# A change to a kernel

A Trainium2 kernel in raw Bass. Each change is traced through the code before it is run; then its result is given, and at the end why.

## The inputs

From the reference program:

~~~python
kernel_name = 'mk_lm_tower_d1_tok_ids512_r4_9d927a'
~~~

The reference program's inputs, by name, type and shape:

~~~text
x: int32 [2, 2048]
L0_tok_weight: float32 [64, 128]
L0_tok_end_ids: int32 [2]
L0_attn_Wq: float32 [8, 16]
L0_attn_Wk: float32 [8, 16]
L0_attn_Wv: float32 [8, 16, 16]
L0_attn_Wm: float32 [128, 128]
L0_ffn_ln_g: float32 [128]
L0_ffn_ln_b: float32 [128]
L0_ffn_w_r: float32 [8, 128]
L0_ffn_b_r: float32 [8]
L0_ffn_W1: float32 [8, 128, 512]
L0_ffn_b1: float32 [8, 512]
L0_ffn_W2: float32 [8, 512, 128]
L0_ffn_b2: float32 [8, 128]
~~~

## The kernel

This version passes the check below. Parts that the changes do not touch are left out, as marked.

~~~python
from contextlib import ExitStack
import numpy as np
import concourse.bass as bass
from concourse import mybir
F32 = mybir.dt.float32
F32R = mybir.dt.float32r
BF16 = mybir.dt.bfloat16
I32 = mybir.dt.int32
ALU = mybir.AluOpType
ACT = mybir.ActivationFunctionType
AX = mybir.AxisListType
P = 128
B, T, D = 2, 2048, 128
SYM = 64
STATES = 3
CLS = STATES * SYM
ROWS = B * CLS
NT = ROWS // P
H, HD = 8, 16
HA = HD + 1
VB = 2 * HA
LOW = 32
KR = LOW + B * H
Q_HI, Q_LO = 2 * LOW, 3 * LOW
E, DH = 8, 512
FT = DH // P
J = T // P
EPS = 1e-5
HALF = 64
PAIRS = H // 2
ABSENT = 1e18
BANK = 512
UNITS = NT * PAIRS
HT = 2 * B
def build(nc, x, weight, end_ids, columns, wv, wm, b_r, w1, ffn_columns, b2, w2, out):
    ctx = ExitStack()
    with ctx:
        def sb(name, shape, dt=F32):
            return ctx.enter_context(nc.sbuf_tensor(name, shape, dt))
        def sem(name):
            return ctx.enter_context(nc.semaphore(name))
        ps = ctx.enter_context(nc.psum_tensor("ps", [P, 8, BANK], F32))
# ... lines 43 to 53 left out
        b1_col = ffn_cols[:, E:].rearrange("p (e t) -> p e t", e=E)
        b2_rows = sb("b2_rows", [P, E, D])
        w1_f = sb("w1_f", [P, E, DH])
        w2_f = sb("w2_f", [P, E, FT, D])
        w1_hi = sb("w1_hi", [P, E, DH], F32R)
        w1_lo = sb("w1_lo", [P, E, DH], F32R)
# ... lines 60 to 71 left out
        before = sb("before", [P, E, E])
# ... lines 73 to 93 left out
        cls_dram = nc.dram_tensor("cls_dram", [1, B * J * P], BF16).ap()
# ... lines 95 to 132 left out
        hn_t = sb("hn_t", [P, ROWS])
        hn_hi = sb("hn_hi", [P, ROWS], F32R)
        hn_lo = sb("hn_lo", [P, ROWS], F32R)
# ... lines 136 to 144 left out
        gate = sb("gate", [P, NT, E])
        acc = sb("acc", [P, NT, D])
        tab = sb("tab", [P, NT, 2, D], F32R)
        hid = prob_flat[:, 0:2 * FT * ROWS].rearrange("p (k t r) -> p k t r", k=2, t=FT)
# ... lines 149 to 152 left out
        cols_in = sem("cols_in")
        wv_in = sem("wv_in")
        small_in = sem("small_in")
        w1_in = [sem(f"w1_in{i}") for i in range(4)]
        b2_in = sem("b2_in")
        w2_in = [sem(f"w2_in{i}") for i in range(4)]
# ... lines 159 to 196 left out
        shift_ready = sem("shift_ready")
# ... lines 198 to 220 left out
        heads_ready = sem("heads_ready")
        att_done = sem("att_done")
        att_read = sem("att_read")
        h1_ready = sem("h1_ready")
# ... lines 225 to 227 left out
        hnt_ready = sem("hnt_ready")
        hn_split = sem("hn_split")
        logit_done = sem("logit_done")
        logit_read = sem("logit_read")
        gap_ready = sem("gap_ready")
        tanh_ready = sem("tanh_ready")
        w1_hi_ready = sem("w1_hi_ready")
        w1_lo_ready = sem("w1_lo_ready")
        up_done = sem("up_done")
        gelu_ready = sem("gelu_ready")
        down_done = sem("down_done")
        acc_step = sem("acc_step")
        weighed = sem("weighed")
        clsdram_out = sem("clsdram_out")
        clsall_in = sem("clsall_in")
        hot_out = sem("hot_out")
        table_ready = sem("table_ready")
        y_done = sem("y_done")
        y_hi = sem("y_hi")
# ... lines 247 to 249 left out
        BK_QUERY, BK_KEY, BK_CLS = 4, 3, 2
        DIRECT_BANKS = (0, 1)
        TURNED_BANKS = (2, 4, 5)
        NEAR_BANKS = (3, 2, 1)
        O_BANKS = (7, 6)
        CHAIN_BANKS = (3, 0, 3)
        ROUTE_BANKS = (4, 5, 4)
        TILE_COLS = (slice(0, P), slice(P, 2 * P), slice(HALF, HALF + P))
        HOT_RUN = J // 2
        HOT_STEPS = HT * J // HOT_RUN
        Y_GROUPS = B * J // 2
        OUTPUTS = [(0, 1), (1, 1)] + [(g, 2) for g in range(2, Y_GROUPS - 2, 2)] + [(Y_GROUPS - 2, 1), (Y_GROUPS - 1, 1)]
        SMALL = 3
        def heads_parts(i):
            return (1, 3, 4)[i]
        def tile(i):
            return slice(i * P, (i + 1) * P)
        def att_bank(i):
            return CHAIN_BANKS[i]
        def direct_bank(n):
            return ps[:, DIRECT_BANKS[n % 2], 0:CLS * 2]
        def turned_bank(n):
            return ps[:, TURNED_BANKS[n % 3], 0:ROWS]
        block = ctx.enter_context(nc.Block())
        @block.sync
        def _(sp):
            sp.dma_start(x_i[:], x.rearrange("b (p j) -> p b j", p=P)).then_inc(x_in, 16)
            sp.dma_start(emb[:], weight).then_inc(emb_in, 16)
            sp.dma_start(wv_rows[:], wv).then_inc(wv_in, 16)
            for i in range(4):
                sp.dma_start(w1_f[:, 2 * i:2 * i + 2, :],
                             w1[2 * i:2 * i + 2].rearrange("e d f -> d e f")).then_inc(w1_in[i], 16)
            for i in range(4):
                for e in (2 * i, 2 * i + 1):
                    sp.dma_start(w2_f[:, e], w2[e].rearrange("(t f) d -> f t d", f=P)).then_inc(w2_in[i], 16)
            sp.dma_start(b2_rows[:].rearrange("p e d -> p (e d)"), b2.to_broadcast([P, E * D])).then_inc(b2_in, 16)
            sp.wait_ge(clsrow_ready, 1)
            sp.dma_start(cls_dram.rearrange("o (k p) -> (o k) p", p=P), cls_row[:]).then_inc(clsdram_out, 16)
            sp.wait_ge(clsdram_out, 16)
            sp.dma_start(cls_all[:].rearrange("p k t -> p (k t)"),
                         cls_dram.to_broadcast([P, B * J * P])).then_inc(clsall_in, 16)
            for n, (g, size) in enumerate(OUTPUTS):
                b, j = g * 2 // J, g * 2 % J
                sp.wait_ge(y_ready, g + size)
                sp.dma_start(out[b].rearrange("(p j) d -> p j d", j=J)[:, j:j + 2 * size, :],
                             y[:, b, j:j + 2 * size, :]).then_inc(y_out, 16)
            sp.wait_ge(y_out, 16 * len(OUTPUTS))
        @block.gpsimd
        def _(pool):
            n = 0
            def step(ins):
                nonlocal n
                n += 1
                ins.then_inc(pool_step, 1)
            def settle():
                pool.wait_ge(pool_step, n)
            G = nc.gpsimd
            step(G.memset(ident[:], 0.0))
# ... lines 308 to 315 left out
            G.iota(iota_row[:], pattern=[[1, SYM]], base=0, channel_multiplier=0,
                   allow_small_or_imprecise_dtypes=True).then_inc(iota_ready, 1)
            step(G.affine_select(out=head_mask[:], in_=head_mask[:], compare_op=ALU.is_ge, fill=0.0,
                                 base=0, pattern=[[-HD, H]], channel_multiplier=1))
# ... lines 320 to 322 left out
            G.iota(iota_code[:], pattern=[[1, STATES]], base=0, channel_multiplier=0,
                   allow_small_or_imprecise_dtypes=True).then_inc(iota_ready, 1)
            step(G.memset(neg_half[:], -0.5))
            step(G.memset(batch_sel[:, 0], 1.0))
# ... lines 327 to 350 left out
            G.memset(keys_hl[Q_HI:Q_HI + H].bitcast(F32), -1.0).then_inc(key_zero, 1)
            G.memset(keys_hl[Q_LO:Q_LO + H].bitcast(F32), -1.0).then_inc(key_zero, 1)
            pool.wait_ge(key_zero, 2)
            pool.wait_ge(var_ready, 1)
            G.tensor_tensor(rstd[:, 1, 0:2], var[:, 1, 0:2], neg_half[:, 0:2], ALU.pow).then_inc(rstd_ready, 1)
            def low_w1(e):
                pool.wait_ge(w1_hi_ready, e + 1)
                G.tensor_tensor(w1_lo[:, e], w1_f[:, e], w1_hi[:, e].bitcast(F32), ALU.subtract).then_inc(w1_lo_ready, 1)
            def roots(i):
                for k in (1, 0):
                    pool.wait_ge(var3_ready, 2 * i + 2 - k)
                    G.tensor_tensor(rstd3[:, i, k:k + 1], var3[:, i, k:k + 1], neg_half[:, 0:1],
                                    ALU.pow).then_inc(rstd3_ready, 1)
            pool.wait_ge(var_ready, 2)
            G.tensor_tensor(rstd[:, 0], var[:, 0], neg_half[:], ALU.pow).then_inc(rstd_ready, 1)
            def weigh_counts():
                pool.wait_ge(values_copied, 2)
                pool.wait_ge(row_masks, 2)
                step(G.tensor_tensor(count_half[:], count[:].unsqueeze(2)
                                     .to_broadcast([P, B * STATES, 2]), half_of_row[:].unsqueeze(1)
                                     .to_broadcast([P, B * STATES, 2]), ALU.mult))
                settle()
                pool.wait_ge(value_zero, 1)
                for b in range(B):
                    G.tensor_copy(v_cnt[:, :, :, b * VB:(b + 1) * VB].rearrange("p s k (m e) -> p s k m e", m=2)[..., HD],
# ... lines 376 to 386 left out
            weigh_values(1)
            pool.wait_ge(base_coef, 1)
            for i in range(NT):
                G.tensor_scalar(u_h0[:, i], h0[:, i], base_scale[:, i:i + 1], base_shift[:, i:i + 1], ALU.mult,
                                ALU.add).then_inc(u_ready, 1)
            pool.wait_ge(side_ready, PAIRS - 1)
            pool.wait_ge(last_side, 2)
            for e in range(E):
                low_w1(e)
            for i in range(NT):
                roots(i)
        @block.scalar
        def _(act):
            act.dma_start(ends_i[:], end_ids.to_broadcast([P, 2])).then_inc(end_in, 16)
            act.dma_start(cols[:], columns).then_inc(cols_in, 16)
            for dst, src in ((wm_sb[:], wm), (br_row[:], b_r.to_broadcast([P, E])), (ffn_cols[:], ffn_columns)):
                act.dma_start(dst, src).then_inc(small_in, 16)
            act.wait_ge(ident_ready, 2)
            nc.scalar.activation(warm[:], iota_part[:], ACT.Exp, scale=-1.0)
            act.wait_ge(query_zero, 1)
            act.wait_ge(row_masks, 1)
            nc.scalar.activation(query_side[0:KR].rearrange("p (b q) -> p b q", b=B),
                                 batch_of_row[0:KR].unsqueeze(2).to_broadcast([KR, B, CLS]), ACT.Copy).then_inc(batch_rows, 1)
# ... lines 410 to 412 left out
            for n, (a, z) in enumerate(((0, 2), (2, 3))):
                act.wait_ge(h0_done, n + 1)
                nc.scalar.activation(h0[:, a:z], ps[:, BK_H0, a * D:z * D].rearrange("p (t d) -> p t d", d=D),
                                     ACT.Copy).then_inc(h0_ready, 1)
            def high_w1(e):
                act.wait_ge(w1_in[e // 2], 16)
                nc.scalar.activation(w1_hi[:, e], w1_f[:, e], ACT.Copy).then_inc(w1_hi_ready, 1)
            def squares(n):
                k, st = n // STATES, n % STATES
                act.wait_ge(turned_done, n + 1)
                nc.scalar.activation(prob[:, k, st], turned_bank(n), ACT.Square, scale=0.5).then_inc(square_ready, 1)
            def spread_near(i):
                act.wait_ge(closest_ready, PAIRS * (i + 1))
                nc.scalar.activation(near[:, i], closest[:, i].unsqueeze(2).to_broadcast([P, H, SYM]), ACT.Square,
                                     scale=0.5).then_inc(near_ready, 1)
            def exps(i, k):
                act.wait_ge(shift_ready, i * PAIRS + k + 1)
                p = prob[:, k, :, tile(i)]
                nc.scalar.activation(p, p, ACT.Exp, scale=-1.0).then_inc(prob_ready, 1)
            def turn_heads(i):
                act.wait_ge(headst_done, i + 1)
                nc.scalar.activation(heads_t[:, i], ps[:, att_bank(i), 2 * P:3 * P], ACT.Copy).then_inc(headst_ready, 1)
            def take_residual(i):
                act.wait_ge(mean_read, i + 1)
                nc.scalar.activation(h1[:, i], ps[:, att_bank(i), 3 * P:4 * P], ACT.Copy).then_inc(h1_ready, 1)
            def take_rows(i):
                act.wait_ge(hnt_done, i + 1)
                nc.scalar.activation(hn_t[:, tile(i)], ps[:, ROUTE_BANKS[i], 0:P], ACT.Identity, scale=g_col,
                                     bias=b_col).then_inc(hnt_ready, 1)
            for e in range(4):
                high_w1(e)
            act.wait_ge(xnt_ready, 1)
            nc.scalar.activation(xn_twice[:], ps[:, BK_XNT, 0:CLS].rearrange("p (s c) -> p s c", s=STATES).unsqueeze(2)
                                 .to_broadcast([P, STATES, 2, SYM]), ACT.Copy).then_inc(twice_ready, 1)
            high_w1(4)
            act.wait_ge(queryrow_done, 1)
            nc.scalar.activation(query_side[Q_HI:Q_LO + H].rearrange("p (b q) -> p b q", b=B),
                                 ps[Q_HI:Q_LO + H, BK_QUERY, 0:CLS].unsqueeze(1).to_broadcast([Q_LO + H - Q_HI, B, CLS]),
                                 ACT.Copy).then_inc(query_split, 1)
            high_w1(5)
            act.wait_ge(clsrow_done, 1)
            nc.scalar.activation(cls_row[:], ps[0:B * J, BK_CLS, 0:P], ACT.Copy).then_inc(clsrow_ready, 1)
            high_w1(6)
            high_w1(7)
            def spread_keys(h):
                act.wait_ge(key_split, 2)
                nc.scalar.activation(key_side[:, :, h], keys_hl[:].bitcast(F32), ACT.Copy,
                                     scale=head_of_row[:, h:h + 1]).then_inc(last_side, 1)
            spread_keys(H - 2)
            spread_keys(H - 1)
            act.wait_ge(cols_in, 16)
            squares(0)
            squares(1)
            act.wait_ge(count_done, 1)
            nc.scalar.activation(count[:], ps[:, BK_CNT, 256:256 + B * STATES], ACT.Copy).then_inc(values_copied, 1)
            act.wait_ge(v_done, 1)
            nc.scalar.activation(v_rows[:], ps[:, BK_QV, 0:STATES * D], ACT.Copy).then_inc(values_copied, 1)
            squares(2)
            squares(3)
            squares(4)
            spread_near(0)
            for n in range(5, 9):
                squares(n)
            spread_near(1)
            for n in range(9, 12):
                squares(n)
                exps(0, n - 9)
            exps(0, 3)
            spread_near(2)
            for k in range(PAIRS):
                exps(1, k)
            exps(2, 0)
            turn_heads(0)
            exps(2, 1)
            exps(2, 2)
            exps(2, 3)
            nc.scalar.activation(warm2[:], iota_part[:], ACT.Gelu)
            take_residual(0)
            turn_heads(1)
            take_rows(0)
            turn_heads(2)
            take_residual(1)
            take_rows(1)
            take_residual(2)
            take_rows(2)
            act.wait_ge(small_in, 16 * SMALL)
            for e in range(E):
                for f in range(FT):
                    n = e * FT + f
                    if n == 3:
                        act.wait_ge(gap_ready, 1)
                        nc.scalar.activation(pair_tanh[:], pair_gap[:], ACT.Tanh).then_inc(tanh_ready, 1)
                    act.wait_ge(up_done, n + 1)
                    if e >= 2:
                        act.wait_ge(down_done, NT * (e - 1))
                    nc.scalar.activation(hid[:, e % 2, f], ps[:, n % 4, 0:ROWS], ACT.Gelu,
                                         bias=b1_col[:, e, f:f + 1]).then_inc(gelu_ready, 1)
            for g in range(Y_GROUPS):
                act.wait_ge(y_done, g + 1)
                nc.scalar.activation(y[:, g * 2 // J, g * 2 % J:g * 2 % J + 2],
                                     ps[:, g % 8, :].rearrange("p (j k d) -> p j k d", j=2, k=2)[:, :, 0],
                                     ACT.Copy).then_inc(y_hi, 1)
        @block.vector
        def _(dve):
            n = 0
            def step(ins):
                nonlocal n
                n += 1
                ins.then_inc(dve_step, 1)
            def settle():
                dve.wait_ge(dve_step, n)
            V = nc.vector
# ... lines 525 to 527 left out
            V.tensor_reduce(batch_of_row[:], ident[:].rearrange("p (j b h) -> p b j h", b=B, h=H), AX.XY,
                            ALU.add).then_inc(row_masks, 1)
            step(V.tensor_reduce(head_of_row[:], ident[:].rearrange("p (j h) -> p h j", h=H), AX.X, ALU.add))
            V.tensor_reduce(half_of_row[:], ident[:].rearrange("p (m c) -> p m c", m=2), AX.X, ALU.add).then_inc(row_masks, 1)
            dve.wait_ge(end_in, 16)
            step(V.tensor_copy(ends_f[:], ends_i[:]))
# ... lines 534 to 544 left out
            for b in range(B):
                V.tensor_tensor_scan(local[:, b, ::-1], no_end[:, b, ::-1], code[:, b, ::-1], 0.0,
                                     ALU.mult, ALU.add).then_inc(total_ready, 1)
            for s, k in ((1, 1), (2, 0)):
                step(V.tensor_scalar(end_hot[:, s:s + 1], iota_part[0:SYM], ends_f[0:SYM, k:k + 1], 1.5,
# ... lines 550 to 554 left out
            def hot_symbols(q):
                c = slice(q * J // 4, (q + 1) * J // 4)
                block = [P, J // 4, B, SYM]
                V.tensor_tensor(hot_sym[:, c], x_f[:].rearrange("p b j -> p j b")[:, c].unsqueeze(3).to_broadcast(block),
                                iota_row[:].unsqueeze(1).unsqueeze(1).to_broadcast(block), ALU.is_equal).then_inc(hot_ready, 1)
# ... lines 560 to 636 left out
            def residual_coefficients():
                dve.wait_ge(rstd_ready, 2)
                step(V.tensor_scalar(base_scale[:], rstd[:, 0], 1.0, None, ALU.add))
                V.scalar_tensor_tensor(out=base_shift[:], in0=mv[:, :, 0], scalar=-1.0, in1=rstd[:, 0], op0=ALU.mult,
                                       op1=ALU.mult).then_inc(base_coef, 1)
# ... lines 642 to 649 left out
            def spread_keys(k):
                pair = [P, STATES, 2, SYM]
                V.tensor_tensor(key_side[:, :, 2 * k:2 * k + 2], keys_hl[:].bitcast(F32).unsqueeze(2).to_broadcast(pair),
                                head_of_row[:, 2 * k:2 * k + 2].unsqueeze(1).unsqueeze(3).to_broadcast(pair),
                                ALU.mult).then_inc(side_ready, 1)
            def closest_keys(i, k):
                n = i * PAIRS + k
                dve.wait_ge(direct_done, n + 1)
                V.tensor_reduce(closest[:, i, 2 * k:2 * k + 2],
                                direct_bank(n).rearrange("p (s m c) -> p m s c", s=STATES, m=2), AX.XY, ALU.min,
                                apply_absolute_value=True).then_inc(closest_ready, 1)
            def shift(i, k):
                dve.wait_ge(square_ready, STATES * (k + 1))
                dve.wait_ge(neart_done, i + 1)
                p = prob[:, k, :, tile(i)]
                V.tensor_tensor(p, p, ps[:, NEAR_BANKS[i], k * P:(k + 1) * P].unsqueeze(1).to_broadcast([P, STATES, P]),
                                ALU.subtract).then_inc(shift_ready, 1)
            def class_ids():
                for t, a, z, own, first in ((0, 0, P, 1, 0), (1, 0, HALF, 1, P), (1, HALF, P, 0, -1), (2, 0, HALF, 0, -1),
                                            (2, HALF, P, 1, -HALF), (3, 0, P, 1, HALF)):
                    step(V.tensor_scalar(hot_id[a:z, t:t + 1], iota_part[a:z], float(own), float(first), ALU.mult,
                                         ALU.add))
            def normalise_heads(i):
                dve.wait_ge(o_done, PAIRS * (i + 1))
                o = (ps[:, O_BANKS[i % 2]].rearrange("p (k n) -> p k n", k=PAIRS)[:, :, 0:B * VB]
                     .rearrange("p k (b m e) -> p b k m e", b=B, m=2))
                rows = ((0, P, i // 2),) if i != 1 else ((0, HALF, 0), (HALF, P, 1))
                for a, z, b in rows:
                    step(V.reciprocal(rden[a:z, i], o[a:z, b, :, :, HD]))
                settle()
                for a, z, b in rows:
                    V.tensor_tensor(heads[a:z, i], o[a:z, b, :, :, 0:HD], rden[a:z, i].unsqueeze(3)
                                    .to_broadcast([z - a, PAIRS, 2, HD]), ALU.mult).then_inc(heads_ready, 1)
            def residual(i):
                dve.wait_ge(att_done, i + 1)
                V.bn_stats(stats3[:, i], ps[:, att_bank(i), 3 * P:4 * P]).then_inc(mean_read, 1)
                dve.wait_ge(mean_read, i + 1)
                step(V.bn_aggr(mv3[:, i], stats3[:, i]))
                settle()
                V.tensor_scalar(var3[:, i, 1:2], mv3[:, i, 1:2], 1.0 + EPS, EPS * EPS, ALU.mult, ALU.add).then_inc(var3_ready, 1)
                V.tensor_scalar(var3[:, i, 0:1], mv3[:, i, 1:2], EPS, None, ALU.add).then_inc(var3_ready, 1)
            def double_norm(i):
                dve.wait_ge(rstd3_ready, 2 * i + 1)
                dve.wait_ge(h1_ready, i + 1)
                V.tensor_scalar(hn[:, i], h1[:, i], mv3[:, i, 0:1], rstd3[:, i, 1:2], ALU.subtract, ALU.mult).then_inc(hn_ready, 1)
            def split_rows(i):
                c = slice(i * P, (i + 1) * P)
                dve.wait_ge(hnt_ready, i + 1)
                V.tensor_copy(hn_hi[:, c], hn_t[:, c]).then_inc(hn_split, 1)
                dve.wait_ge(hn_split, 2 * i + 1)
                V.tensor_tensor(hn_lo[:, c], hn_t[:, c], hn_hi[:, c].bitcast(F32), ALU.subtract).then_inc(hn_split, 1)
            def read_logits(i):
                dve.wait_ge(logit_done, i + 1)
                V.tensor_tensor(logit[:, i], ps[:, ROUTE_BANKS[i], P:P + E], br_row[:], ALU.add).then_inc(logit_read, 1)
            def base_rows(i):
                dve.wait_ge(rstd3_ready, 2 * i + 2)
                step(V.tensor_scalar(acc[:, i], h1[:, i], mv3[:, i, 0:1], rstd3[:, i, 0:1], ALU.subtract, ALU.mult))
                settle()
                V.tensor_tensor(acc[:, i], h1[:, i], acc[:, i], ALU.add).then_inc(acc_step, 1)
            spread_keys(0)
            spread_keys(1)
            spread_keys(2)
            closest_keys(0, 0)
            residual_coefficients()
            for u in range(1, 2 * PAIRS):
                closest_keys(u // PAIRS, u % PAIRS)
            for k in range(PAIRS):
                shift(0, k)
                closest_keys(2, k)
            for k in range(PAIRS):
                shift(1, k)
            normalise_heads(0)
            for k in range(PAIRS):
                shift(2, k)
            normalise_heads(1)
            dve.wait_ge(small_in, 16 * SMALL)
            residual(0)
            normalise_heads(2)
            double_norm(0)
            residual(1)
            split_rows(0)
            double_norm(1)
            residual(2)
            read_logits(0)
            split_rows(1)
            double_norm(2)
            read_logits(1)
            base_rows(0)
            split_rows(2)
            read_logits(2)
            base_rows(1)
            dve.wait_ge(logit_read, NT)
            pairs = [P, NT, E, E]
            other = logit[:].unsqueeze(2).to_broadcast(pairs)
            own = logit[:].unsqueeze(3).to_broadcast(pairs)
            step(V.tensor_tensor(tie, other, own, ALU.is_equal))
            step(V.tensor_tensor(above[:], other, own, ALU.is_gt))
# ... lines 747 to 758 left out
            settle()
            V.scalar_tensor_tensor(out=pair_gap[:], in0=pair_sum[:].to_broadcast([P, NT, E]), scalar=-0.5, in1=logit[:],
                                   op0=ALU.mult, op1=ALU.add).then_inc(gap_ready, 1)
            dve.wait_ge(tanh_ready, 1)
            step(V.scalar_tensor_tensor(out=gate[:], in0=pair_tanh[:], scalar=1.0, in1=pair_half[:], op0=ALU.add, op1=ALU.mult))
            def weigh_bias(e, i):
                dve.wait_ge(acc_step, NT * (e + 1))
                V.scalar_tensor_tensor(out=acc[:, i], in0=b2_rows[:, e], scalar=gate[:, i, e:e + 1], in1=acc[:, i],
                                       op0=ALU.mult, op1=ALU.add).then_inc(acc_step, 1)
            def weigh(e, i):
                m = e * NT + i
                dve.wait_ge(down_done, m + 1)
                if e >= 1:
                    dve.wait_ge(weighed, m - NT + 1)
                V.scalar_tensor_tensor(out=acc[:, i], in0=ps[:, 4 + m % 4, 0:D], scalar=gate[:, i, e:e + 1],
                                       in1=acc[:, i], op0=ALU.mult, op1=ALU.add).then_inc(weighed, 1)
            def make_table(i):
                dve.wait_ge(weighed, NT * (E - 1) + i + 1)
                V.tensor_copy(tab[:, i, 0], acc[:, i]).then_inc(table_ready, 1)
                dve.wait_ge(table_ready, 2 * i + 1)
                V.tensor_tensor(tab[:, i, 1], acc[:, i], tab[:, i, 0].bitcast(F32), ALU.subtract).then_inc(table_ready, 1)
            def one_hot(g):
                t, j = g // (J // HOT_RUN), g % (J // HOT_RUN) * HOT_RUN
                dve.wait_ge(clsall_in, 16)
                k = t // 2 * J + j
                V.tensor_scalar(hot[:, t, j:j + HOT_RUN], cls_all[:, k:k + HOT_RUN],
                                hot_id[:, t:t + 1], None, ALU.is_equal).then_inc(hot_out, 1)
            base_rows(2)
            class_ids()
            settle()
            dve.wait_ge(b2_in, 16)
            for e in range(E):
                for i in range(NT):
                    weigh_bias(e, i)
            dve.wait_ge(acc_step, NT * (E + 1))
            for e in range(E - 1):
                for i in range(NT):
                    weigh(e, i)
                one_hot(e)
            one_hot(HOT_STEPS - 1)
            for i in range(NT):
                weigh(E - 1, i)
                make_table(i)
            for g in range(Y_GROUPS):
                dve.wait_ge(y_hi, g + 1)
                dst = y[:, g * 2 // J, g * 2 % J:g * 2 % J + 2]
                V.tensor_tensor(dst, ps[:, g % 8, :].rearrange("p (j k d) -> p j k d", j=2, k=2)[:, :, 1], dst,
                                ALU.add).then_inc(y_ready, 1)
        @block.tensor
        def _(pe):
            M = nc.tensor.matmul
            gathered = gather[:].rearrange("k s c -> k (s c)")
            def embed(i):
                return M(ps[:, BK_H0, i * D:(i + 1) * D], gathered[:, TILE_COLS[i]], emb[:], start=True, stop=True)
            def emit_counts(q):
                pe.wait_ge(hot_ready, q + 1)
                for j in range(q * J // 4, (q + 1) * J // 4):
                    mm = M(ps[0:B * STATES, BK_CNT, 128:128 + B * SYM], hot_code[:, j].rearrange("p b s -> p (b s)"),
                           hot_sym[:, j].rearrange("p b c -> p (b c)"), start=(j == 0), stop=(j == J - 1))
                return mm
# ... lines 819 to 853 left out
            def values():
                pe.wait_ge(diag_ready, 1)
                pe.wait_ge(twice_ready, 1)
                for st in range(STATES):
                    mm = M(ps[:, BK_QV, st * D:(st + 1) * D], xn_twice[:, st].rearrange("p m c -> p (m c)"), wv_diag[:],
                           start=True, stop=True)
                mm.then_inc(v_done, 1)
            def wait_side(k):
                if k < PAIRS - 1:
                    pe.wait_ge(side_ready, k + 1)
                else:
                    pe.wait_ge(last_side, 2)
            def direct(n):
                i, k = n // PAIRS, n % PAIRS
                if i == 0:
                    wait_side(k)
                if n == 0:
                    pe.wait_ge(query_split, 2)
                    pe.wait_ge(batch_rows, 1)
                if n >= 2:
                    pe.wait_ge(closest_ready, n - 1)
                M(direct_bank(n), query_side[:, tile(i)],
                  key_side[:, :, 2 * k:2 * k + 2].rearrange("p s m c -> p s (m c)"), start=True,
                  stop=True).then_inc(direct_done, 1)
            def turned(n):
                k, st = n // STATES, n % STATES
                wait_side(k)
                if n >= 3:
                    pe.wait_ge(square_ready, n - 2)
                elif n == 0:
                    pe.wait_ge(clsrow_ready, 1)
                elif n == 1:
                    pe.wait_ge(query_split, 2)
                elif n == 2:
                    pe.wait_ge(twice_ready, 1)
                M(turned_bank(n), key_side[:, st, 2 * k:2 * k + 2].rearrange("p m c -> p (m c)"), query_side[:],
                  start=True, stop=True).then_inc(turned_done, 1)
            def turn_near(i):
                pe.wait_ge(near_ready, i + 1)
                if i == 0:
                    pe.wait_ge(key_split, 2)
                elif i == 1:
                    pe.wait_ge(square_ready, PAIRS * STATES - 2)
                for k in range(PAIRS):
                    mm = nc.tensor.transpose(ps[:, NEAR_BANKS[i], k * P:(k + 1) * P],
                                             near[:, i, 2 * k:2 * k + 2].rearrange("p m c -> p (m c)"), ident[:])
                mm.then_inc(neart_done, 1)
            def weighted(i, k):
                pe.wait_ge(prob_ready, i * PAIRS + k + 1)
                if i == 0 and k == 0:
                    pe.wait_ge(clsrow_ready, 1)
                    pe.wait_ge(v_ready, B + B * STATES)
                if k == 0 and i >= 2:
                    pe.wait_ge(heads_ready, heads_parts(i - 2))
                for st in range(STATES):
                    mm = M(ps[:, O_BANKS[i % 2], k * P:(k + 1) * P], prob[:, k, st, tile(i)], v_cnt[:, st, k],
                           start=(st == 0), stop=(st == STATES - 1))
                mm.then_inc(o_done, 1)
            def turn_back(i):
                pe.wait_ge(heads_ready, heads_parts(i))
                if i == 0:
                    pe.wait_ge(shift_ready, PAIRS)
                nc.tensor.transpose(ps[:, att_bank(i), 2 * P:3 * P], heads[:, i].rearrange("p k m d -> p (k m d)"),
                                    ident[:]).then_inc(headst_done, 1)
            def output(i):
                if i == 0:
                    pe.wait_ge(small_in, 16 * SMALL)
                pe.wait_ge(u_ready, i + 1)
                pe.wait_ge(headst_ready, i + 1)
                M(ps[:, att_bank(i), 3 * P:4 * P], ident[:], u_h0[:, i], start=True, stop=False)
                M(ps[:, att_bank(i), 3 * P:4 * P], heads_t[:, i], wm_sb[:], start=False, stop=True).then_inc(att_done, 1)
            def turn_rows(i):
                pe.wait_ge(hn_ready, i + 1)
                if i == 2:
                    pe.wait_ge(logit_read, 1)
                nc.tensor.transpose(ps[:, ROUTE_BANKS[i], 0:P], hn[:, i], ident[:]).then_inc(hnt_done, 1)
            def route(i):
                pe.wait_ge(hnt_ready, i + 1)
                M(ps[:, ROUTE_BANKS[i], P:P + E], hn_t[:, i * P:(i + 1) * P], wr_t, start=True, stop=True).then_inc(logit_done, 1)
            values()
            for n in range(8):
                direct(n)
                turned(n)
            turn_near(0)
            for n in range(8, 12):
                direct(n)
                turned(n)
            turn_near(1)
            for k in range(PAIRS):
                weighted(0, k)
            turn_near(2)
            weighted(1, 0)
            weighted(1, 1)
            turn_back(0)
            weighted(1, 2)
            weighted(1, 3)
            output(0)
            for k in range(PAIRS):
                weighted(2, k)
            turn_back(1)
            output(1)
            turn_back(2)
            turn_rows(0)
            route(0)
            output(2)
            turn_rows(1)
            route(1)
            def up(e, f, rows=slice(0, ROWS)):
                k = e * FT + f
                pe.wait_ge(w1_lo_ready, e + 1)
                if k >= 4:
                    pe.wait_ge(gelu_ready, k - 3)
                dst = ps[:, k % 4, rows]
                c = slice(f * P, (f + 1) * P)
                M(dst, w1_hi[:, e, c], hn_hi[:, rows], start=True, stop=False)
                M(dst, w1_hi[:, e, c], hn_lo[:, rows], start=False, stop=False)
                return M(dst, w1_lo[:, e, c], hn_hi[:, rows], start=False, stop=True)
            def down(e, i):
                m = e * NT + i
                if i == 0:
                    pe.wait_ge(w2_in[e // 2], 32)
                    if e == 0:
                        pe.wait_ge(logit_read, NT)
                    pe.wait_ge(gelu_ready, FT * (e + 1))
                if m >= 4:
                    pe.wait_ge(weighed, m - 3)
                for f in range(FT):
                    mm = M(ps[:, 4 + m % 4, 0:D], hid[:, e % 2, f, tile(i)], w2_f[:, e, f], start=(f == 0), stop=(f == FT - 1))
                mm.then_inc(down_done, 1)
            early_rows, late_rows = slice(0, 2 * P), slice(2 * P, ROWS)
            pe.wait_ge(hn_split, 4)
            pe.wait_ge(shift_ready, UNITS)
            for f in range(FT - 1):
                up(0, f, early_rows)
            turn_rows(2)
            route(2)
            pe.wait_ge(hn_split, 2 * NT)
            for f in range(FT):
                up(0, f, late_rows if f < FT - 1 else slice(0, ROWS)).then_inc(up_done, 1)
            for e in range(1, E):
                for f in range(FT):
                    up(e, f).then_inc(up_done, 1)
                for i in range(NT):
                    down(e - 1, i)
            for i in range(NT):
                down(E - 1, i)
            pe.wait_ge(gelu_ready, E * FT)
            pe.wait_ge(hot_out, HOT_STEPS)
            for g in range(Y_GROUPS):
                b, j0 = g * 2 // J, g * 2 % J
                pe.wait_ge(table_ready, 4 if g < 7 else 6)
                if g >= 8:
                    pe.wait_ge(y_ready, g - 7)
                whole, shared = ((0, 0), (1, 1)) if b == 0 else ((3, 2), (2, 1))
                for k in range(2):
                    dst = ps[:, g % 8, k * 2 * D:(k + 1) * 2 * D]
                    for n, (t, i) in enumerate((whole, shared)):
                        mm = M(dst, hot[:, t, j0 + k], tab[:, i].rearrange("p k d -> p (k d)"), start=(n == 0), stop=(n == 1))
                mm.then_inc(y_done, 1)
def kernel(**inputs):
    import concourse.bacc as bacc
# ... lines 1015 to 1031 left out
    for name, a in laid.items():
        a = np.ascontiguousarray(a)
        arrays[f"in_{name}"] = a
        args.append(nc.dram_tensor(f"in_{name}", a.shape, mybir.dt.from_np(a.dtype), kind="ExternalInput").ap())
    args.append(nc.dram_tensor("out_y", (B, T, D), F32, kind="ExternalOutput").ap())
# ... lines 1037 to 1040 left out
~~~

## The check

Each version is built for the chip and then run in the instruction-level simulator with its race detector on. The run must end, and the outputs must be finite and agree with the reference within bounds. A version can fail by a data race, a semaphore race, a deadlock, NaN or inf, wrong values, a read of memory that it has not written, or a refusal by the build. The simulator fills memory that was never written with NaN and refuses most reads of bytes that still belong to an earlier tile. The race detector takes semaphore waits and drains, with what follows from them, as order. Queue order serves between TensorE's matmuls and transposes, except in the row-tile case below; on another engine it does not order a compute instruction's write after an earlier compute instruction's read, whatever the distance. It also counts as data races, when nothing orders them, two engines on one PSUM bank and 32-partition quadrant, reads included; two matmuls from different row tiles of one tiling mode into one bank and quadrant; and two Pool instructions in which different Q7 cores both read or both write the same 16 partitions, the cores being counted from each operand's start partition. A wait on an engine's compute instruction covers its earlier compute instructions. Most reads of SBUF or PSUM bytes last written under another tensor's name are refused, padding included.

## Change 1, to the kernel above

~~~diff
--- before.py
+++ after.py
@@ -237,7 +237,8 @@
         gelu_ready = sem("gelu_ready")
         down_done = sem("down_done")
         acc_step = sem("acc_step")
-        weighed = sem("weighed")
+        first_done = sem("first_done")
+        first_ready = sem("first_ready")
         clsdram_out = sem("clsdram_out")
         clsall_in = sem("clsall_in")
         hot_out = sem("hot_out")
@@ -254,6 +255,8 @@
         O_BANKS = (7, 6)
         CHAIN_BANKS = (3, 0, 3)
         ROUTE_BANKS = (4, 5, 4)
+        FIRST_BANKS = (1, 2, 6)
+        FIRST_DOWN = (7, 5, 4)
         TILE_COLS = (slice(0, P), slice(P, 2 * P), slice(HALF, HALF + P))
         HOT_RUN = J // 2
         HOT_STEPS = HT * J // HOT_RUN
@@ -266,6 +269,12 @@
             return slice(i * P, (i + 1) * P)
         def att_bank(i):
             return CHAIN_BANKS[i]
+        def down_bank(e, i):
+            return FIRST_DOWN[i] if e == 0 else 4 + ((e - 1) * NT + i) % 4
+        def weigh_step(e, i):
+            return NT + 2 * NT * e + (NT if e == E - 1 else 0) + i + 1
+        def bias_step(e, i):
+            return NT + 2 * NT * e + (0 if e == E - 1 else NT) + i + 1
         def direct_bank(n):
             return ps[:, DIRECT_BANKS[n % 2], 0:CLS * 2]
         def turned_bank(n):
@@ -354,7 +363,7 @@
             pool.wait_ge(var_ready, 1)
             G.tensor_tensor(rstd[:, 1, 0:2], var[:, 1, 0:2], neg_half[:, 0:2], ALU.pow).then_inc(rstd_ready, 1)
             def low_w1(e):
-                pool.wait_ge(w1_hi_ready, e + 1)
+                pool.wait_ge(w1_hi_ready, e)
                 G.tensor_tensor(w1_lo[:, e], w1_f[:, e], w1_hi[:, e].bitcast(F32), ALU.subtract).then_inc(w1_lo_ready, 1)
             def roots(i):
                 for k in (1, 0):
@@ -391,10 +400,12 @@
                                 ALU.add).then_inc(u_ready, 1)
             pool.wait_ge(side_ready, PAIRS - 1)
             pool.wait_ge(last_side, 2)
-            for e in range(E):
+            for e in range(1, 6):
                 low_w1(e)
             for i in range(NT):
                 roots(i)
+            for e in range(6, E):
+                low_w1(e)
         @block.scalar
         def _(act):
             act.dma_start(ends_i[:], end_ids.to_broadcast([P, 2])).then_inc(end_in, 16)
@@ -439,20 +450,19 @@
                 act.wait_ge(hnt_done, i + 1)
                 nc.scalar.activation(hn_t[:, tile(i)], ps[:, ROUTE_BANKS[i], 0:P], ACT.Identity, scale=g_col,
                                      bias=b_col).then_inc(hnt_ready, 1)
-            for e in range(4):
+            for e in range(1, 5):
                 high_w1(e)
             act.wait_ge(xnt_ready, 1)
             nc.scalar.activation(xn_twice[:], ps[:, BK_XNT, 0:CLS].rearrange("p (s c) -> p s c", s=STATES).unsqueeze(2)
                                  .to_broadcast([P, STATES, 2, SYM]), ACT.Copy).then_inc(twice_ready, 1)
-            high_w1(4)
+            high_w1(5)
             act.wait_ge(queryrow_done, 1)
             nc.scalar.activation(query_side[Q_HI:Q_LO + H].rearrange("p (b q) -> p b q", b=B),
                                  ps[Q_HI:Q_LO + H, BK_QUERY, 0:CLS].unsqueeze(1).to_broadcast([Q_LO + H - Q_HI, B, CLS]),
                                  ACT.Copy).then_inc(query_split, 1)
-            high_w1(5)
+            high_w1(6)
             act.wait_ge(clsrow_done, 1)
             nc.scalar.activation(cls_row[:], ps[0:B * J, BK_CLS, 0:P], ACT.Copy).then_inc(clsrow_ready, 1)
-            high_w1(6)
             high_w1(7)
             def spread_keys(h):
                 act.wait_ge(key_split, 2)
@@ -460,52 +470,66 @@
                                      scale=head_of_row[:, h:h + 1]).then_inc(last_side, 1)
             spread_keys(H - 2)
             spread_keys(H - 1)
-            act.wait_ge(cols_in, 16)
-            squares(0)
-            squares(1)
             act.wait_ge(count_done, 1)
             nc.scalar.activation(count[:], ps[:, BK_CNT, 256:256 + B * STATES], ACT.Copy).then_inc(values_copied, 1)
             act.wait_ge(v_done, 1)
             nc.scalar.activation(v_rows[:], ps[:, BK_QV, 0:STATES * D], ACT.Copy).then_inc(values_copied, 1)
-            squares(2)
-            squares(3)
-            squares(4)
+            act.wait_ge(cols_in, 16)
+            for n in range(0, 3):
+                squares(n)
             spread_near(0)
-            for n in range(5, 9):
+            for n in range(3, 6):
                 squares(n)
+            exps(0, 0)
+            for n in range(6, 9):
+                squares(n)
+            exps(0, 1)
             spread_near(1)
             for n in range(9, 12):
                 squares(n)
-                exps(0, n - 9)
+            exps(0, 2)
+            spread_near(2)
             exps(0, 3)
-            spread_near(2)
             for k in range(PAIRS):
                 exps(1, k)
+            turn_heads(0)
             exps(2, 0)
-            turn_heads(0)
             exps(2, 1)
             exps(2, 2)
+            take_residual(0)
             exps(2, 3)
             nc.scalar.activation(warm2[:], iota_part[:], ACT.Gelu)
-            take_residual(0)
+            act.wait_ge(small_in, 16 * SMALL)
+            def first_gelu(i, f):
+                act.wait_ge(first_done, i + 1)
+                nc.scalar.activation(hid[:, 0, f, tile(i)], ps[:, FIRST_BANKS[i], f * P:(f + 1) * P], ACT.Gelu,
+                                     bias=b1_col[:, 0, f:f + 1]).then_inc(first_ready, 1)
+            take_rows(0)
             turn_heads(1)
-            take_rows(0)
             turn_heads(2)
             take_residual(1)
+            first_gelu(0, 0)
             take_rows(1)
+            first_gelu(0, 1)
             take_residual(2)
+            first_gelu(0, 2)
+            first_gelu(0, 3)
+            first_gelu(1, 0)
             take_rows(2)
-            act.wait_ge(small_in, 16 * SMALL)
-            for e in range(E):
+            for f in range(1, FT):
+                first_gelu(1, f)
+            for f in range(FT):
+                first_gelu(2, f)
+            for e in range(1, E):
                 for f in range(FT):
-                    n = e * FT + f
-                    if n == 3:
+                    n = (e - 1) * FT + f
+                    if n == 1:
                         act.wait_ge(gap_ready, 1)
                         nc.scalar.activation(pair_tanh[:], pair_gap[:], ACT.Tanh).then_inc(tanh_ready, 1)
                     act.wait_ge(up_done, n + 1)
                     if e >= 2:
                         act.wait_ge(down_done, NT * (e - 1))
-                    nc.scalar.activation(hid[:, e % 2, f], ps[:, n % 4, 0:ROWS], ACT.Gelu,
+                    nc.scalar.activation(hid[:, e % 2, f], ps[:, f, 0:ROWS], ACT.Gelu,
                                          bias=b1_col[:, e, f:f + 1]).then_inc(gelu_ready, 1)
             for g in range(Y_GROUPS):
                 act.wait_ge(y_done, g + 1)
@@ -709,35 +733,47 @@
             spread_keys(0)
             spread_keys(1)
             spread_keys(2)
-            closest_keys(0, 0)
-            residual_coefficients()
-            for u in range(1, 2 * PAIRS):
-                closest_keys(u // PAIRS, u % PAIRS)
             for k in range(PAIRS):
-                shift(0, k)
-                closest_keys(2, k)
-            for k in range(PAIRS):
-                shift(1, k)
+                closest_keys(0, k)
+                if k == 0:
+                    residual_coefficients()
+            closest_keys(1, 0)
+            closest_keys(1, 1)
+            shift(0, 0)
+            closest_keys(1, 2)
+            closest_keys(1, 3)
+            shift(0, 1)
+            closest_keys(2, 0)
+            closest_keys(2, 1)
+            shift(0, 2)
+            closest_keys(2, 2)
+            closest_keys(2, 3)
+            shift(0, 3)
+            shift(1, 0)
+            shift(1, 1)
             normalise_heads(0)
-            for k in range(PAIRS):
-                shift(2, k)
-            normalise_heads(1)
+            shift(1, 2)
+            shift(1, 3)
+            shift(2, 0)
+            shift(2, 1)
             dve.wait_ge(small_in, 16 * SMALL)
             residual(0)
+            shift(2, 2)
+            normalise_heads(1)
+            shift(2, 3)
+            double_norm(0)
             normalise_heads(2)
-            double_norm(0)
             residual(1)
-            split_rows(0)
             double_norm(1)
             residual(2)
+            split_rows(0)
+            double_norm(2)
             read_logits(0)
             split_rows(1)
-            double_norm(2)
-            read_logits(1)
             base_rows(0)
             split_rows(2)
+            read_logits(1)
             read_logits(2)
-            base_rows(1)
             dve.wait_ge(logit_read, NT)
             pairs = [P, NT, E, E]
             other = logit[:].unsqueeze(2).to_broadcast(pairs)
@@ -762,18 +798,16 @@
             dve.wait_ge(tanh_ready, 1)
             step(V.scalar_tensor_tensor(out=gate[:], in0=pair_tanh[:], scalar=1.0, in1=pair_half[:], op0=ALU.add, op1=ALU.mult))
             def weigh_bias(e, i):
-                dve.wait_ge(acc_step, NT * (e + 1))
+                dve.wait_ge(acc_step, bias_step(e, i) - NT)
                 V.scalar_tensor_tensor(out=acc[:, i], in0=b2_rows[:, e], scalar=gate[:, i, e:e + 1], in1=acc[:, i],
                                        op0=ALU.mult, op1=ALU.add).then_inc(acc_step, 1)
             def weigh(e, i):
-                m = e * NT + i
-                dve.wait_ge(down_done, m + 1)
-                if e >= 1:
-                    dve.wait_ge(weighed, m - NT + 1)
-                V.scalar_tensor_tensor(out=acc[:, i], in0=ps[:, 4 + m % 4, 0:D], scalar=gate[:, i, e:e + 1],
-                                       in1=acc[:, i], op0=ALU.mult, op1=ALU.add).then_inc(weighed, 1)
+                dve.wait_ge(down_done, e * NT + i + 1)
+                dve.wait_ge(acc_step, weigh_step(e, i) - NT)
+                V.scalar_tensor_tensor(out=acc[:, i], in0=ps[:, down_bank(e, i), 0:D], scalar=gate[:, i, e:e + 1],
+                                       in1=acc[:, i], op0=ALU.mult, op1=ALU.add).then_inc(acc_step, 1)
             def make_table(i):
-                dve.wait_ge(weighed, NT * (E - 1) + i + 1)
+                dve.wait_ge(acc_step, weigh_step(E - 1, i))
                 V.tensor_copy(tab[:, i, 0], acc[:, i]).then_inc(table_ready, 1)
                 dve.wait_ge(table_ready, 2 * i + 1)
                 V.tensor_tensor(tab[:, i, 1], acc[:, i], tab[:, i, 0].bitcast(F32), ALU.subtract).then_inc(table_ready, 1)
@@ -783,18 +817,19 @@
                 k = t // 2 * J + j
                 V.tensor_scalar(hot[:, t, j:j + HOT_RUN], cls_all[:, k:k + HOT_RUN],
                                 hot_id[:, t:t + 1], None, ALU.is_equal).then_inc(hot_out, 1)
+            base_rows(1)
             base_rows(2)
             class_ids()
             settle()
             dve.wait_ge(b2_in, 16)
-            for e in range(E):
-                for i in range(NT):
-                    weigh_bias(e, i)
-            dve.wait_ge(acc_step, NT * (E + 1))
             for e in range(E - 1):
                 for i in range(NT):
                     weigh(e, i)
+                for i in range(NT):
+                    weigh_bias(e, i)
                 one_hot(e)
+            for i in range(NT):
+                weigh_bias(E - 1, i)
             one_hot(HOT_STEPS - 1)
             for i in range(NT):
                 weigh(E - 1, i)
@@ -931,77 +966,131 @@
                 pe.wait_ge(hnt_ready, i + 1)
                 M(ps[:, ROUTE_BANKS[i], P:P + E], hn_t[:, i * P:(i + 1) * P], wr_t, start=True, stop=True).then_inc(logit_done, 1)
             values()
-            for n in range(8):
-                direct(n)
+            direct(0)
+            turned(0)
+            direct(1)
+            direct(2)
+            turned(1)
+            direct(3)
+            for n in range(2, 4):
                 turned(n)
+            direct(4)
+            turned(4)
+            direct(5)
+            turned(5)
             turn_near(0)
-            for n in range(8, 12):
-                direct(n)
-                turned(n)
+            direct(6)
+            turned(6)
+            direct(7)
+            turned(7)
+            turned(8)
+            weighted(0, 0)
+            direct(8)
+            turned(9)
+            direct(9)
+            turned(10)
+            turned(11)
+            weighted(0, 1)
+            direct(10)
+            direct(11)
+            weighted(0, 2)
             turn_near(1)
-            for k in range(PAIRS):
-                weighted(0, k)
+            weighted(0, 3)
             turn_near(2)
             weighted(1, 0)
             weighted(1, 1)
             turn_back(0)
             weighted(1, 2)
+            output(0)
             weighted(1, 3)
-            output(0)
-            for k in range(PAIRS):
-                weighted(2, k)
+            weighted(2, 0)
+            weighted(2, 1)
+            weighted(2, 2)
+            turn_rows(0)
+            weighted(2, 3)
+            def first_up(i, f):
+                if f == 0:
+                    pe.wait_ge(hnt_ready, i + 1)
+                    if i == 0:
+                        pe.wait_ge(w1_in[0], 16)
+                        pe.wait_ge(shift_ready, UNITS)
+                    if i == 2:
+                        pe.wait_ge(heads_ready, heads_parts(1))
+                mm = M(ps[:, FIRST_BANKS[i], f * P:(f + 1) * P], w1_f[:, 0, f * P:(f + 1) * P], hn_t[:, tile(i)],
+                       start=True, stop=True)
+                if f == FT - 1:
+                    mm.then_inc(first_done, 1)
+            def first_down(i):
+                if i == 0:
+                    pe.wait_ge(w2_in[0], 32)
+                    pe.wait_ge(heads_ready, heads_parts(2))
+                else:
+                    pe.wait_ge(logit_read, i + 1)
+                for f in range(FT):
+                    pe.wait_ge(first_ready, FT * i + f + 1)
+                    mm = M(ps[:, FIRST_DOWN[i], 0:D], hid[:, 0, f, tile(i)], w2_f[:, 0, f], start=(f == 0), stop=(f == FT - 1))
+                mm.then_inc(down_done, 1)
             turn_back(1)
+            turn_back(2)
             output(1)
-            turn_back(2)
-            turn_rows(0)
+            first_up(0, 0)
+            first_up(0, 1)
+            output(2)
+            first_up(0, 2)
+            first_up(0, 3)
             route(0)
-            output(2)
             turn_rows(1)
             route(1)
-            def up(e, f, rows=slice(0, ROWS)):
-                k = e * FT + f
-                pe.wait_ge(w1_lo_ready, e + 1)
+            for f in range(FT):
+                first_up(1, f)
+            turn_rows(2)
+            first_down(0)
+            route(2)
+            for f in range(FT):
+                first_up(2, f)
+            first_down(1)
+            def up(e, f):
+                k = (e - 1) * FT + f
+                pe.wait_ge(w1_lo_ready, e)
                 if k >= 4:
                     pe.wait_ge(gelu_ready, k - 3)
-                dst = ps[:, k % 4, rows]
+                elif f == 0:
+                    pe.wait_ge(hn_split, 2 * NT)
+                    pe.wait_ge(h1_ready, NT)
+                    pe.wait_ge(first_ready, 2 * FT)
+                dst = ps[:, f, 0:ROWS]
                 c = slice(f * P, (f + 1) * P)
-                M(dst, w1_hi[:, e, c], hn_hi[:, rows], start=True, stop=False)
-                M(dst, w1_hi[:, e, c], hn_lo[:, rows], start=False, stop=False)
-                return M(dst, w1_lo[:, e, c], hn_hi[:, rows], start=False, stop=True)
+                M(dst, w1_hi[:, e, c], hn_hi[:], start=True, stop=False)
+                M(dst, w1_hi[:, e, c], hn_lo[:], start=False, stop=False)
+                return M(dst, w1_lo[:, e, c], hn_hi[:], start=False, stop=True)
             def down(e, i):
-                m = e * NT + i
+                m = (e - 1) * NT + i
                 if i == 0:
                     pe.wait_ge(w2_in[e // 2], 32)
-                    if e == 0:
-                        pe.wait_ge(logit_read, NT)
-                    pe.wait_ge(gelu_ready, FT * (e + 1))
+                    pe.wait_ge(gelu_ready, FT * e)
                 if m >= 4:
-                    pe.wait_ge(weighed, m - 3)
+                    pe.wait_ge(acc_step, weigh_step(1 + (m - 4) // NT, (m - 4) % NT))
+                elif m == 0:
+                    pe.wait_ge(first_ready, NT * FT)
+                    pe.wait_ge(acc_step, weigh_step(0, NT - 1))
                 for f in range(FT):
-                    mm = M(ps[:, 4 + m % 4, 0:D], hid[:, e % 2, f, tile(i)], w2_f[:, e, f], start=(f == 0), stop=(f == FT - 1))
+                    mm = M(ps[:, down_bank(e, i), 0:D], hid[:, e % 2, f, tile(i)], w2_f[:, e, f], start=(f == 0), stop=(f == FT - 1))
                 mm.then_inc(down_done, 1)
-            early_rows, late_rows = slice(0, 2 * P), slice(2 * P, ROWS)
-            pe.wait_ge(hn_split, 4)
-            pe.wait_ge(shift_ready, UNITS)
-            for f in range(FT - 1):
-                up(0, f, early_rows)
-            turn_rows(2)
-            route(2)
-            pe.wait_ge(hn_split, 2 * NT)
-            for f in range(FT):
-                up(0, f, late_rows if f < FT - 1 else slice(0, ROWS)).then_inc(up_done, 1)
             for e in range(1, E):
                 for f in range(FT):
                     up(e, f).then_inc(up_done, 1)
                 for i in range(NT):
-                    down(e - 1, i)
+                    if e > 1:
+                        down(e - 1, i)
+                    elif i == NT - 1:
+                        first_down(i)
             for i in range(NT):
                 down(E - 1, i)
-            pe.wait_ge(gelu_ready, E * FT)
+            pe.wait_ge(gelu_ready, (E - 1) * FT)
             pe.wait_ge(hot_out, HOT_STEPS)
             for g in range(Y_GROUPS):
                 b, j0 = g * 2 // J, g * 2 % J
-                pe.wait_ge(table_ready, 4 if g < 7 else 6)
+                pe.wait_ge(table_ready, 4 if g < 4 else 6)
                 if g >= 8:
                     pe.wait_ge(y_ready, g - 7)
                 whole, shared = ((0, 0), (1, 1)) if b == 0 else ((3, 2), (2, 1))
~~~

### Trace

1. The diff in order.
 - Semaphores: `weighed` goes; `first_done` and `first_ready` arrive.
 - Constants: `FIRST_BANKS = (1, 2, 6)`, `FIRST_DOWN = (7, 5, 4)`, and helpers `down_bank`, `weigh_step`, `bias_step`.
 - Pool: `low_w1` runs e = 1..5, then `roots`, then 6..7; its wait becomes `e`.
 - ACT: `high_w1` from 1; squares, exps and head copies reordered; `first_gelu` writes `hid[:, 0]`; the main gelu starts at e = 1.
 - DVE: `closest_keys`, `shift`, `normalise_heads`, `residual` and the rest reordered; `acc` updates all count in `acc_step`.
 - PE: attention reordered; `first_up` and `first_down` for expert 0; `up`/`down` renumbered; the final table wait switches at g = 4.

2. Split weights. `high_w1(1)` is the first increment, so `w1_hi_ready >= e` covers expert e, and `up` waits `w1_lo_ready >= e`. Slice 0 of `w1_hi` and `w1_lo` is never written; does anything read it? `first_up` reads `w1_f[:, 0]`, covered by `w1_in[0]`, and `up` begins at e = 1. The matmul is F32 on F32. Closed.

3. First attention trips, for deadlock. PE reaches `turn_near(0)` after direct 0..5 and turned 0..5. `direct(5)` needs `closest_ready` 4, and DVE does tile 0 first. `turned(5)` needs `square_ready` 3, and ACT does squares 0..2 first. `spread_near(0)` needs closest 4. DVE then does closest(1,0) and (1,1), needing `direct_done` 6, then shift(0,0), needing square 3 and `neart_done` 1. All are available.

4. Middle trips. `weighted(0, 0)` needs `prob_ready` 1: exps(0,0) follows squares 3..5 (turned 0..5) and shift 1. `direct(8)` needs closest 7, whose source `direct(6)` precedes it. `turned(9..11)` need squares 7..9, and turned 6..8 precede `weighted(0, 0)`. `weighted(0, 1)` needs shift 2, after closest 8 (direct 7). exps(0,2) needs shift 3, after closest 10 (direct 9). exps(0,3) follows `spread_near(2)`, needing closest 12; direct 10 and 11 precede `weighted(0, 2)`, which only needs prob 3. No cycle. `v_ready` 8 comes from partly omitted Pool code; the printed part waits `values_copied` 2, now issued earlier on ACT, and `count_done` is not incremented in the printed PE code from `values()` on. The omitted lines stay undecided.

5. Later attention. `turn_back(0)` needs heads 1; `normalise_heads(0)` needs `o_done` 4. `output(0)` needs `turn_heads(0)`, after exps(1,3), which needs only DVE's shift(1,3). `weighted(2, 2)` needs shift(2,2), which follows `residual(0)`, fed by `output(0)`. `turn_rows(0)` needs `double_norm(0)`: heads(1) (o_done 8), shift(2,3), root 1 from Pool, and `take_residual(0)`, placed before exps(2,3). None needs `weighted(2, 3)`. Closed.

6. Is bank 3 reused too early by `turn_back(2)`, now before `output(1)`? Its old readers are `turn_heads(0)`, `take_residual(0)` and DVE's `bn_stats`. `turn_back(2)` waits `heads_ready` 4, from `normalise_heads(2)`, after `double_norm(0)`, which waited `h1_ready` 1; that covers the ACT readers, and `take_residual(0)` itself waited `mean_read` 1. Bank 0 in `turn_back(1)` had `closest` readers, all before heads 3. Closed.

7. `FIRST_BANKS`. Bank 1 held near(2), read by shift(2, *): `shift_ready >= UNITS`. Bank 2 held near(1), read by earlier shifts, the same wait. Bank 6 held weighted(1, *): `heads_ready` 3. ACT reads each bank only after `first_done`, incremented on the last of four matmuls. Closed for conflicts.

8. `hid[:, 0]` aliases the front of `prob`: elements 0..1535, pairs 0 and part of 1. Could `first_gelu` overwrite prob still being read? `first_done` 1 follows `weighted(2, 3)` on PE, and a wait on an engine's compute instruction covers its earlier compute instructions. ACT's own exps are ordered through `prob_ready` and that same wait. Expert 1 writes the other half after `up_done`, later still.

9. Expert 0 chain. ACT: rows 0, heads 1, heads 2, residual 1, gelu(0,0), rows 1, gelu(0,1), residual 2, gelu(0,2), (0,3), (1,0), rows 2. PE: turn_back 1, 2, output 1, first_up(0,0..1), output 2, first_up(0,2..3), route 0, turn_rows 1, route 1, first_up 1, turn_rows 2, first_down 0, route 2. gelu(0,0) needs the first first_up group, whose `output(2)` needs heads 2 already copied. route(1) needs rows 1, after gelu(0,0). turn_rows(2) needs h1 3, after gelu(0,1), and `logit_read` 1. rows 2 needs turn_rows(2); gelu(1,0) before it needs `first_done` 2, earlier on PE. No cycle.

10. `FIRST_DOWN`. Bank 7: heads 4 covers `normalise_heads(2)`. Bank 5: `logit_read` 2. Bank 4: `logit_read` 3. The `take_rows` reads precede the corresponding route through `hnt_ready`. The value waits run `first_ready` 1..12, which matches ACT's increment order.

11. `up(1, f)` uses banks 0..3. Banks 0 and 3: `h1_ready` 3 covers `take_residual`, which waited `mean_read`. Banks 1 and 2: `first_ready` 8. For k = 4, `gelu_ready` 1 frees bank 0; for k = 27, 24. ACT's tanh at n = 1 needs only logits. Gelu e = 2 overwrites `hid[:, 0]` after `down_done` 3, and `first_down(2)` is issued before `up(2, 0)`.

12. `down`. m = 0..3 use banks 4, 5, 6, 7. At m = 0 it waits `first_ready` 12 (bank 6) and `weigh_step(0, 2)` = 6 (banks 4, 5, 7). m = 4 waits `weigh_step(1, 0)` = 10. m = 20 waits the read of m = 16, `weigh_step(6, 1)` = 41. `gelu_ready >= FT*e` gives 4 for e = 1.

13. `acc_step` by hand: base 1..3; weigh(0) 4..6; bias(0) 7..9; weigh(1) 10..12; weigh(6) 40..42; bias(6) 43..45; bias(7) 46..48; weigh(7) 49..51. The helpers give the same, and each wait minus 3 names that tile's preceding update. Every increment is from DVE, in order, so no other increment can meet a wait. `gate` and `hot_id` are settled before the first `weigh`; `b2_in` is waited.

14. Output. g = 0..3 use banks 0..3, released by `gelu_ready` 28, and need tables 0 and 1 (4). g = 4 uses bank 4, last written at m = 20 and read by weigh(7,2); `table_ready` 6 covers that. Bank 7 at m = 19 is weigh(7,1), covered as well. One-hot steps number 7 + 1 = 8, matching `HOT_STEPS`.

15. Forecast: no fault stands. The riskiest new access is `first_gelu` writing over `prob`, closed by `act.wait_ge(first_done, i + 1)` behind `weighted(2, 3)`; next is early bank 4 output, closed by `4 if g < 4 else 6`. The residue is omitted Pool code feeding `v_ready`. A pass is expected.

Verdict before the run: it passes the check (chance of passing: 88 in 100).

### Result

The version passed the check. It also gave the right result on a Trainium2 chip.

## Why change 1 passed

A near version failed with a data race:

~~~text
PsumBankConflict: PSUM bank conflict (core 0): PE WRITE(ps) and the earlier DVE READ(ps) both use PSUM bank 4, partitions 0-31, and nothing orders them: the earlier instruction is DVE instruction #192 and engine PE is only synchronized with DVE instructions through #191.
[cut]
~~~

From that version to this one:

~~~diff
--- before.py
+++ after.py
@@ -1091,5 +1091,5 @@
             for g in range(Y_GROUPS):
                 b, j0 = g * 2 // J, g * 2 % J
-                pe.wait_ge(table_ready, 4 if g < 7 else 6)
+                pe.wait_ge(table_ready, 4 if g < 4 else 6)
                 if g >= 8:
                     pe.wait_ge(y_ready, g - 7)
~~~

The riskiest place is the first output write into bank 4. `down_bank` gives expert 7 m = 18, 19, 20, so banks 6, 7, 4. The last `weigh(7, 2)` therefore reads bank 4, and group g = 4 writes it through `ps[:, g % 8, ...]`. The line `pe.wait_ge(table_ready, 4 if g < 4 else 6)` holds it: `table_ready` 6 comes only after `make_table(2)`, issued behind `weigh(7, 2)` and waiting for its `acc_step` 51.

The near version kept `4 if g < 7 else 6`. Groups 4 to 6 then waited only for `make_table(1)`. The message names PE WRITE against DVE READ in bank 4, with PE synchronized only through #191. Likely #191 is the second instruction of `make_table(1)`, the subtract, and #192 is `weigh(7, 2)`.

The old constant was right in the old kernel: m = 21, 22, 23 put the last read in bank 7, so among the first eight groups only g = 7 needed 6. Dropping expert 0 from that numbering moved it. Data need does not show this, since the first eight groups read tables 0 and 1 only.

The deciding rule, from the stated check and the PSUM page of the Trainium skill, is that two engines on one bank and quadrant need an order.

The trace in hindsight. Step 14 decided it: it placed m = 20 in bank 4, named `weigh(7,2)` as the reader and closed it with `table_ready` 6. Step 15 ranked this wait second, behind `first_gelu` over `prob`; the near run shows the wait is load-bearing. The recounts agree: `weigh_step(6, 1)` is 41, the `acc_step` total is 51, `gelu_ready` ends at 28, and 7 + 1 one-hot steps match `HOT_STEPS`. Step 4 left `count_done` and `v_ready` open because their lines are left out, and step 8 relies on the unprinted layout of `prob_flat`; the passing run settles both for the simulator, and the correct chip result agrees.

To carry over. When a change renumbers a bank rotation, recompute which bank the last reader holds and recheck every later wait threshold that was chosen from the old rotation, even where the data dependency alone would allow the write.
